# EdgeConv message passing with segment-max, residual and layernorm for a 6250-node graph: a full hand-synchronised kernel on five engines

A Trainium2 kernel in raw Bass, reviewed for correctness before it was run.

## The reference

~~~python
import numpy as np
import jax
import jax.numpy as jnp
def _softmax(x, axis=-1):
    return jax.nn.softmax(x, axis=axis)
def _gelu(x):
    return jax.nn.gelu(x, approximate=True)
def _silu(x):
    return jax.nn.silu(x)
def _sigmoid(x):
    return jax.nn.sigmoid(x)
def _layernorm(x, axis=-1, eps=1e-05):
    m = jnp.mean(x, axis=axis, keepdims=True)
    v = jnp.var(x, axis=axis, keepdims=True)
    return (x - m) / jnp.sqrt(v + eps)
def _scatter_add(tgt, idx, src, axis=0):
    return tgt.at[idx].add(src)
def _segment_sum(src, seg, n):
    return jax.ops.segment_sum(src, seg, n)
kernel_name = 'mk_gnn_resnorm_d1_gnn_r8_04a72b'
def setup_inputs(seed: int=0):
    np.random.seed(seed)
    _w = jnp.asarray
    def _rec_inputs():
        import jax
        import jax.numpy as jnp
        _gk = jax.random.key(seed)
        x = -0.0008691 + 1 * jax.random.normal(jax.random.fold_in(_gk, 1), (6250, 128), jnp.float32)
        _s = jax.random.randint(jax.random.fold_in(_gk, 2), (100000,), 0, 6250, jnp.int32)
        _d = jax.random.randint(jax.random.fold_in(_gk, 3), (100000,), 0, 6250, jnp.int32)
        _loop = jnp.arange(6250, dtype=jnp.int32)
        src = jnp.concatenate([_s, _d, _loop])
        dst = jnp.concatenate([_d, _s, _loop])
        _o = jnp.argsort(dst, stable=True)
        src = src[_o]
        dst = dst[_o]
        return (x, src, dst)
    x, src, dst = _rec_inputs()
    def _L0_gnn_setup():
        import jax, jax.numpy as jnp
        import numpy as np
        N_NODES = 1250
        N_EDGES = 80000
        IN_CH = 128
        OUT_CH = 128
        key = jax.random.key(seed)
        k1, k2, k3, k4 = jax.random.split(key, 4)
        x = jax.random.normal(k1, (N_NODES, IN_CH), dtype=jnp.float32)
        edge_index = jax.random.randint(k2, (2, N_EDGES), 0, N_NODES, dtype=jnp.int64)
        bound = 1.0 / np.sqrt(2 * IN_CH)
        W = jax.random.uniform(k3, (OUT_CH, 2 * IN_CH), dtype=jnp.float32, minval=-bound, maxval=bound)
        b = jax.random.uniform(k4, (OUT_CH,), dtype=jnp.float32, minval=-bound, maxval=bound)
        return {'x': x, 'W': W, 'b': b, 'edge_index': edge_index}
    _L0_gnn_all = _L0_gnn_setup()
    _L0_gnn_in = {k: v for k, v in _L0_gnn_all.items() if k in ('W', 'b')}
    del _L0_gnn_all
    return {'x': x, 'src': src, 'dst': dst, 'L0_gnn_W': _L0_gnn_in['W'], 'L0_gnn_b': _L0_gnn_in['b']}
def reference(x, src, dst, L0_gnn_W, L0_gnn_b):
    import jax
    import jax.numpy as jnp
    def _L0_gnn_ref(x, W, b, edge_index):
        import jax, jax.numpy as jnp
        import numpy as np
        N_NODES = 1250
        N_EDGES = 80000
        IN_CH = 128
        OUT_CH = 128
        src, dst = (edge_index[0], edge_index[1])
        x_i = x[dst]
        x_j = x[src]
        feat = jnp.concatenate([x_i, x_j - x_i], axis=-1)
        msg = feat @ W.T + b
        out = jax.ops.segment_max(msg, dst, num_segments=x.shape[0])
        return jnp.where(jnp.isfinite(out), out, 0.0)
    edge_index = jnp.stack([src, dst])
    x = _layernorm(x + _L0_gnn_ref(x, L0_gnn_W, L0_gnn_b, edge_index), axis=-1)
    return x
_drawn_inputs = setup_inputs
def setup_inputs(seed=0):
    import zlib
    import numpy as np
    out = dict(_drawn_inputs(seed))
    spreads = {}
    factors = {}
    for name, (base, spread) in spreads.items():
        noise = np.random.default_rng([zlib.crc32(name.encode()), seed]).standard_normal(out[name].shape)
        drawn = base * np.exp(spread * noise) if base else spread * noise
        out[name] = jnp.asarray(drawn.astype(out[name].dtype))
    for name, factor in factors.items():
        out[name] = (out[name] * factor).astype(out[name].dtype)
    return out
~~~

## The kernel

A first version; none has passed the check yet.

The kernel splits the edge linear layer into a node term A = x(W1−W2)ᵀ + b and a table B = xW2ᵀ, so that each message is A[dst] + B[src]. The sorted edges are laid out 1612 to a partition. B rows are gathered, and a running max that resets at segment starts is written to a DRAM history. One-hot matmuls count the edges per node to find each segment's last row, and a transposed scan repairs segments that cross partitions. The node maxima are then gathered, added to A and x with a finiteness mask, and layer-normalised in overlapped output chunks.

~~~python
from contextlib import ExitStack
import concourse.bass as bass
from concourse import mybir
P = 128
F32 = mybir.dt.float32
BF16 = mybir.dt.bfloat16
I32 = mybir.dt.int32
ALU = mybir.AluOpType
ACT = mybir.ActivationFunctionType
AX_X = mybir.AxisListType.X
HUGE = 3.0e38
ROUND = 12582912.0
FAR = float(1 << 20)
EPS = 1e-5
def largest_divisor(n, most):
    return max(d for d in range(1, most + 1) if n % d == 0)
def build(nc, x, src, dst, W, b, out):
    N, D = x.shape
    E, = src.shape
    HI = largest_divisor(N, P - 1)
    LO = N // HI
    EDGE_COLS = -(-E // P)
    LAST_COLS = E - (P - 1) * EDGE_COLS
    U = largest_divisor(EDGE_COLS // 2, 16)
    BLOCKS = EDGE_COLS // U
    PAIRS = BLOCKS // 2
    assert PAIRS * 2 * U == EDGE_COLS and 0 < LAST_COLS <= EDGE_COLS and D == P
    HISTORY_ROWS = P * EDGE_COLS
    GROUP = 4
    GROUPS = -(-LO // GROUP)
    CHUNK_GROUPS = [0, 2, 5, 8, 11, GROUPS]
    CHUNKS = len(CHUNK_GROUPS) - 1
    CHUNK_LO = [min(g * GROUP, LO) for g in CHUNK_GROUPS]
    OUT_LO = [0, 10, 20, 30, 38, 44, 48, LO]
    OUTS = len(OUT_LO) - 1
    OUT_W = max(OUT_LO[i + 1] - OUT_LO[i] for i in range(OUTS))
    HI_SPLIT = [(0, HI // 16 * 16), (HI // 16 * 16, HI)]
    EDGE_SPLIT = [(0, 112), (112, P - 1)]
    table = nc.dram_tensor("table", [N, D], F32, kind="Internal").ap()
    history = nc.dram_tensor("history", [HISTORY_ROWS + P, D], F32, kind="Internal").ap()
    history_cols = history[0:HISTORY_ROWS, :].rearrange("(p k) d -> p (k d)", p=P)
    x_rows = x.rearrange("(h l) d -> h (l d)", l=LO)
    table_rows = table.rearrange("(h l) d -> h (l d)", l=LO)
    out_rows = out.rearrange("(h l) d -> h (l d)", l=LO)
    with ExitStack() as ctx:
        def sb(name, shape, dt=F32):
            return ctx.enter_context(nc.sbuf_tensor(name, shape, dt))
        def ps(name, shape):
            return ctx.enter_context(nc.psum_tensor(name, shape, F32))
        def sem(name):
            return ctx.enter_context(nc.semaphore(name))
        x_sb = sb("x_sb", [P, LO, D])
        xT = sb("xT", [P, LO, HI])
        A = sb("A", [P, LO, D])
        M = sb("M", [P, LO, D])
        finite = sb("finite", [P, 2, OUT_W, D], I32)
        w_sb = sb("w_sb", [P, 2 * D])
        w_diff = sb("w_diff", [P, D])
        w2T = sb("w2T", [P, D])
        wdT = sb("wdT", [P, D])
        b_bc = sb("b_bc", [P, D])
        ident = sb("ident", [P, P])
        before = sb("before", [P, P])
        digit_i = sb("digit_i", [P, P], I32)
        digit = sb("digit", [P, P], BF16)
        zeros = sb("zeros", [P, P], BF16)
        eps = sb("eps", [P, 1])
        src_sb = sb("src_sb", [P, EDGE_COLS], I32)
        dst_i = sb("dst_i", [P, EDGE_COLS + 2], I32)
        dst_f = sb("dst_f", [P, EDGE_COLS + 2])
        change = sb("change", [P, EDGE_COLS + 1])
        col_i = sb("col_i", [P, EDGE_COLS], I32)
        work = sb("work", [P, EDGE_COLS])
        hi_bf = sb("hi_bf", [P, EDGE_COLS], BF16)
        lo_bf = sb("lo_bf", [P, EDGE_COLS], BF16)
        stage = [sb(f"stage{i}", [P, U], I32) for i in range(2)]
        rows = [sb(f"rows{i}", [P, U, D]) for i in range(2)]
        running = [sb(f"running{i}", [P, U, D]) for i in range(2)]
        hot_hi = [sb(f"hot_hi{i}", [P, U, HI], BF16) for i in range(2)]
        hot_lo = [sb(f"hot_lo{i}", [P, U, LO], BF16) for i in range(2)]
        count = sb("count", [P, LO])
        upto = sb("upto", [P, LO])
        rowsum = sb("rowsum", [P, 1])
        offset = sb("offset", [P, 1])
        end_idx = sb("end_idx", [P, LO], I32)
        nonempty = sb("nonempty", [P, LO])
        ones_lo = sb("ones_lo", [P, LO])
        flags = sb("flags", [P, 2])
        caps = sb("caps", [P, 2])
        full_bc = sb("full_bc", [P, P])
        full_capT = sb("full_capT", [P, P])
        first_end = sb("first_end", [P, 1])
        has_end = sb("has_end", [P, 1])
        base_i = sb("base_i", [P, 2], I32)
        base_f = sb("base_f", [P, 2])
        fix_from = sb("fix_from", [P, 1])
        fix_to = sb("fix_to", [P, 1])
        fix_from_i = sb("fix_from_i", [P, 1], I32)
        fix_to_i = sb("fix_to_i", [P, 1], I32)
        fix_rows = sb("fix_rows", [P, D])
        fixed = sb("fixed", [P, D])
        carryT = sb("carryT", [P, P + 1])
        stats = sb("stats", [P, LO, 6])
        mean_var = sb("mean_var", [P, LO, 2])
        std = sb("std", [P, LO])
        rstd = sb("rstd", [P, LO])
        shift = sb("shift", [P, LO])
        p_xT = [ps(f"p_xT{i}", [P, 512]) for i in range(2)]
        p_B = [ps(f"p_B{i}", [P, 512]) for i in range(2)]
        p_w = ps("p_w", [P, 512])
        p_count = ps("p_count", [P, 512])
        p_small = ps("p_small", [P, 512])
        p_carry = ps("p_carry", [P, 512])
        s_const = sem("s_const")
        s_x = [sem(f"s_x{c}") for c in range(CHUNKS)]
        s_w = sem("s_w")
        s_edges_clear = sem("s_edges_clear")
        s_edges = sem("s_edges")
        s_wdiff = sem("s_wdiff")
        s_pw = sem("s_pw")
        s_wT = sem("s_wT")
        s_pxT = sem("s_pxT")
        s_xT = sem("s_xT")
        s_pB = sem("s_pB")
        s_B = sem("s_B")
        s_pA = sem("s_pA")
        s_A = sem("s_A")
        s_table = sem("s_table")
        s_dve = sem("s_dve")
        s_fullbc = sem("s_fullbc")
        s_pfull = sem("s_pfull")
        s_staged = sem("s_staged")
        s_rows = [sem(f"s_rows{i}") for i in range(2)]
        s_steps = sem("s_steps")
        s_hot = sem("s_hot")
        s_counted = sem("s_counted")
        s_history = [sem(f"s_history{i}") for i in range(2)]
        s_rowsum = sem("s_rowsum")
        s_poffset = sem("s_poffset")
        s_ends = sem("s_ends")
        s_fix_read = sem("s_fix_read")
        s_pT = sem("s_pT")
        s_carryT = sem("s_carryT")
        s_pcarry = sem("s_pcarry")
        s_fixed = sem("s_fixed")
        s_fix_written = sem("s_fix_written")
        s_max = [sem(f"s_max{c}") for c in range(OUTS)]
        s_var = sem("s_var")
        s_std = sem("s_std")
        s_shift = sem("s_shift")
        s_normed = sem("s_normed")
        s_out = sem("s_out")
        block = ctx.enter_context(nc.Block())
        LAST = (BLOCKS - 1) % 2
        def group_lo(g):
            return g * GROUP, min((g + 1) * GROUP, LO)
        def chunk_of(g):
            return max(c for c in range(CHUNKS) if CHUNK_GROUPS[c] <= g)
        @block.sync
        def _(sp):
            sp.dma_start(w_sb[:, :], W).then_inc(s_w, 16)
            sp.dma_start(b_bc[:, :], b.rearrange("(a d) -> a d", a=1).to_broadcast([P, D])).then_inc(s_w, 16)
            for c in range(CHUNKS):
                for h0, h1 in HI_SPLIT:
                    sp.dma_start(x_sb[h0:h1, CHUNK_LO[c]:CHUNK_LO[c + 1], :],
                                 x_rows[h0:h1, CHUNK_LO[c] * D:CHUNK_LO[c + 1] * D]).then_inc(s_x[c], 16)
            sp.wait_ge(s_edges_clear, 3)
            src_main = src[0:(P - 1) * EDGE_COLS].rearrange("(p k) -> p k", k=EDGE_COLS)
            for p0, p1 in EDGE_SPLIT:
                sp.dma_start(src_sb[p0:p1, :], src_main[p0:p1, :]).then_inc(s_edges, 16)
            sp.dma_start(src_sb[P - 1:P, 0:LAST_COLS],
                         src[(P - 1) * EDGE_COLS:E].rearrange("(a k) -> a k", a=1)).then_inc(s_edges, 16)
            dst_main = dst[0:(P - 1) * EDGE_COLS].rearrange("(p k) -> p k", k=EDGE_COLS)
            dst_next = dst[EDGE_COLS:EDGE_COLS * P - EDGE_COLS].rearrange("(p k) -> p k", k=EDGE_COLS)
            for p0, p1 in EDGE_SPLIT:
                sp.dma_start(dst_i[p0:p1, 1:EDGE_COLS + 1], dst_main[p0:p1, :]).then_inc(s_edges, 16)
            sp.dma_start(dst_i[P - 1:P, 1:LAST_COLS + 1],
                         dst[(P - 1) * EDGE_COLS:E].rearrange("(a k) -> a k", a=1)).then_inc(s_edges, 16)
            sp.dma_start(dst_i[1:P, 0:1], dst_main[0:P - 1, EDGE_COLS - 1:EDGE_COLS],
                         allow_slow_non_contiguous=True).then_inc(s_edges, 16)
            sp.dma_start(dst_i[0:P - 2, EDGE_COLS + 1:EDGE_COLS + 2], dst_next[:, 0:1],
                         allow_slow_non_contiguous=True).then_inc(s_edges, 16)
            sp.dma_start(dst_i[P - 2:P - 1, EDGE_COLS + 1:EDGE_COLS + 2],
                         dst[(P - 1) * EDGE_COLS:(P - 1) * EDGE_COLS + 1].rearrange("(a k) -> a k", a=1)
                         ).then_inc(s_edges, 16)
            for c in range(CHUNKS):
                sp.wait_ge(s_B, CHUNK_GROUPS[c + 1])
                for h0, h1 in HI_SPLIT:
                    sp.dma_start(table_rows[h0:h1, CHUNK_LO[c] * D:CHUNK_LO[c + 1] * D],
                                 M[h0:h1, CHUNK_LO[c]:CHUNK_LO[c + 1], :]).then_inc(s_table, 16)
            def write_history(j, par):
                sp.wait_ge(s_steps, (j + 1) * U)
                sp.dma_start(history_cols[:, bass.ds(j * (U * D), U * D)],
                             running[par][:, :, :].rearrange("p u d -> p (u d)")).then_inc(s_history[par], 16)
            with sp.Fori(0, PAIRS) as i:
                for par in range(2):
                    write_history(i * 2 + par, par)
            for c in range(OUTS):
                l0, l1 = OUT_LO[c], OUT_LO[c + 1]
                sp.wait_ge(s_normed, l1)
                for h0, h1 in HI_SPLIT:
                    sp.dma_start(out_rows[h0:h1, l0 * D:l1 * D], M[h0:h1, l0:l1, :]).then_inc(s_out, 16)
            sp.wait_ge(s_out, 16 * len(HI_SPLIT) * OUTS)
        @block.gpsimd
        def _(pool):
            pool.memset(ident[:, :], 0.0).then_inc(s_const, 1)
            pool.memset(before[:, :], 0.0).then_inc(s_const, 1)
            pool.memset(src_sb[:, LAST_COLS:EDGE_COLS], 0).then_inc(s_edges_clear, 1)
            pool.memset(dst_i[:, LAST_COLS + 1:EDGE_COLS + 2], N).then_inc(s_edges_clear, 1)
            pool.memset(dst_i[:, 0:1], -1).then_inc(s_edges_clear, 1)
            pool.wait_ge(s_const, 2)
            pool.affine_select(out=ident[:, :], in_=ident[:, :], compare_op=ALU.not_equal, fill=1.0,
                               base=0, pattern=[[-1, P]], channel_multiplier=1).then_inc(s_const, 1)
            pool.affine_select(out=before[:, :], in_=before[:, :], compare_op=ALU.is_ge, fill=1.0,
                               base=0, pattern=[[-1, P]], channel_multiplier=1).then_inc(s_const, 1)
            pool.iota(digit_i[:, :], pattern=[[1, P]], base=0, channel_multiplier=0).then_inc(s_const, 1)
            pool.iota(col_i[:, :], pattern=[[1, EDGE_COLS]], base=0, channel_multiplier=0).then_inc(s_const, 1)
            pool.iota(base_i[:, 0:1], pattern=[[0, 1]], base=0, channel_multiplier=EDGE_COLS).then_inc(s_const, 1)
            pool.iota(base_i[:, 1:2], pattern=[[0, 1]], base=HISTORY_ROWS, channel_multiplier=1
                      ).then_inc(s_const, 1)
            pool.wait_ge(s_table, 16 * len(HI_SPLIT) * CHUNKS)
            def gather_rows(j, par, first):
                pool.wait_ge(s_staged, j + 1)
                if not first:
                    pool.wait_ge(s_steps, (j - 1) * U)
                for u in range(U):
                    pool.indirect_dma_start(
                        out=rows[par][:, u, :], out_offset=None, in_=table[:, :],
                        in_offset=bass.IndirectOffsetOnAxis(ap=stage[par][:, u:u + 1], axis=0),
                    ).then_inc(s_rows[par], 16)
            for par in range(2):
                gather_rows(par, par, True)
            with pool.Fori(1, PAIRS) as i:
                for par in range(2):
                    gather_rows(i * 2 + par, par, False)
            for par in range(2):
                pool.wait_ge(s_history[par], 16 * PAIRS)
            pool.wait_ge(s_ends, 1)
            pool.indirect_dma_start(
                out=fix_rows[:, :], out_offset=None, in_=history[:, :],
                in_offset=bass.IndirectOffsetOnAxis(ap=fix_from_i[:, 0:1], axis=0)).then_inc(s_fix_read, 16)
            pool.wait_ge(s_fixed, 1)
            pool.indirect_dma_start(
                out=history[:, :], out_offset=bass.IndirectOffsetOnAxis(ap=fix_to_i[:, 0:1], axis=0),
                in_=fixed[:, :], in_offset=None).then_inc(s_fix_written, 16)
            pool.wait_ge(s_fix_written, 16)
            for c in range(OUTS):
                for l in range(OUT_LO[c], OUT_LO[c + 1]):
                    pool.indirect_dma_start(
                        out=M[:, l, :], out_offset=None, in_=history[:, :],
                        in_offset=bass.IndirectOffsetOnAxis(ap=end_idx[:, l:l + 1], axis=0),
                    ).then_inc(s_max[c], 16)
        @block.scalar
        def _(act):
            for g in range(GROUPS):
                l0, l1 = group_lo(g)
                act.wait_ge(s_pB, g + 1)
                act.copy(M[0:HI, l0:l1, :].rearrange("p l d -> p (l d)"),
                         p_B[g % 2][0:HI, 0:(l1 - l0) * D]).then_inc(s_B, 1)
            def stage_block(j, i, par, first):
                if not first:
                    act.wait_ge(s_rows[par], i * (16 * U))
                act.copy(stage[par][:, :], src_sb[:, bass.ds(j * U, U)]).then_inc(s_staged, 1)
            act.wait_ge(s_edges, 16 * 9)
            for par in range(2):
                stage_block(par, 0, par, True)
            with act.Fori(1, PAIRS) as i:
                for par in range(2):
                    stage_block(i * 2 + par, i, par, False)
            for c in range(OUTS):
                l0, l1 = OUT_LO[c], OUT_LO[c + 1]
                act.wait_ge(s_var, c + 1)
                act.activation(std[0:HI, l0:l1], mean_var[0:HI, l0:l1, 1], ACT.Sqrt,
                               bias=eps[0:HI, 0:1]).then_inc(s_std, 1)
                act.wait_ge(s_shift, c + 1)
                for l in range(l0, l1):
                    act.activation(M[0:HI, l, :], x_sb[0:HI, l, :], ACT.Identity,
                                   scale=rstd[0:HI, l:l + 1], bias=shift[0:HI, l:l + 1]).then_inc(s_normed, 1)
        @block.tensor
        def _(pe):
            pe.wait_ge(s_const, 4)
            pe.wait_ge(s_wdiff, 1)
            pe.transpose(p_w[:, 0:D], w_sb[:, D:2 * D], ident[:, :]).then_inc(s_pw, 1)
            pe.transpose(p_w[:, D:2 * D], w_diff[:, :], ident[:, :]).then_inc(s_pw, 1)
            def transpose_x(g):
                l0, l1 = group_lo(g)
                for h in range(len(HI_SPLIT)):
                    pe.wait_ge(s_x[chunk_of(g)], 16 * len(HI_SPLIT))
                if g >= 2:
                    pe.wait_ge(s_xT, g - 1)
                for l in range(l0, l1):
                    mm = pe.transpose(p_xT[g % 2][:, (l - l0) * HI:(l - l0 + 1) * HI],
                                      x_sb[0:HI, l, :], ident[0:HI, 0:HI])
                mm.then_inc(s_pxT, 1)
            def project_B(g):
                l0, l1 = group_lo(g)
                pe.wait_ge(s_xT, g + 1)
                if g == 0:
                    pe.wait_ge(s_wT, 2)
                if g >= 2:
                    pe.wait_ge(s_B, g - 1)
                for l in range(l0, l1):
                    mm = pe.matmul(p_B[g % 2][0:HI, (l - l0) * D:(l - l0 + 1) * D], xT[:, l, :], w2T[:, :],
                                   start=True, stop=True)
                mm.then_inc(s_pB, 1)
            def project_A(g):
                l0, l1 = group_lo(g)
                if g < 2:
                    pe.wait_ge(s_B, GROUPS)
                else:
                    pe.wait_ge(s_A, g - 1)
                for l in range(l0, l1):
                    mm = pe.matmul(p_B[g % 2][0:HI, (l - l0) * D:(l - l0 + 1) * D], xT[:, l, :], wdT[:, :],
                                   start=True, stop=True)
                mm.then_inc(s_pA, 1)
            transpose_x(0)
            for g in range(GROUPS):
                if g + 1 < GROUPS:
                    transpose_x(g + 1)
                project_B(g)
            for g in range(GROUPS):
                project_A(g)
            pe.wait_ge(s_fullbc, 1)
            pe.transpose(p_small[:, 0:P], full_bc[:, :], ident[:, :]).then_inc(s_pfull, 1)
            pe.matmul(p_count[0:HI, 0:LO], zeros[:, 0:HI], zeros[:, 0:LO], start=True, stop=False,
                      skip_group_check=True)
            def count_block(j, par):
                pe.wait_ge(s_hot, (j + 1) * 2)
                for u in range(U):
                    mm = pe.matmul(p_count[0:HI, 0:LO], hot_hi[par][:, u, :], hot_lo[par][:, u, :],
                                   start=False, stop=False, skip_group_check=True)
                mm.then_inc(s_counted, 1)
            with pe.Fori(0, PAIRS) as i:
                for par in range(2):
                    count_block(i * 2 + par, par)
            pe.wait_ge(s_rowsum, 1)
            pe.matmul(p_small[0:HI, P:P + 1], before[0:HI, 0:HI], rowsum[0:HI, 0:1],
                      start=True, stop=True).then_inc(s_poffset, 1)
            pe.wait_ge(s_steps, EDGE_COLS)
            pe.transpose(p_carry[:, 0:P], running[LAST][:, U - 1, :], ident[:, :]).then_inc(s_pT, 1)
            pe.wait_ge(s_carryT, 1)
            pe.transpose(p_carry[:, P:2 * P], carryT[:, 0:P], ident[:, :]).then_inc(s_pcarry, 1)
        @block.vector
        def _(dve):
            done = [0]
            def chain(ins):
                done[0] += 1
                ins.then_inc(s_dve, 1)
                dve.wait_ge(s_dve, done[0])
            dve.memset(zeros[:, :], 0.0)
            dve.memset(eps[:, :], EPS)
            dve.memset(ones_lo[:, :], 1.0)
            dve.memset(end_idx[:, :], 0)
            dve.memset(carryT[:, 0:1], 0.0)
            chain(dve.memset(running[1][:, U - 1, :], 0.0))
            dve.wait_ge(s_w, 32)
            dve.tensor_tensor(w_diff[:, :], w_sb[:, 0:D], w_sb[:, D:2 * D], ALU.subtract).then_inc(s_wdiff, 1)
            dve.wait_ge(s_pw, 2)
            dve.tensor_copy(w2T[:, :], p_w[:, 0:D]).then_inc(s_wT, 1)
            dve.tensor_copy(wdT[:, :], p_w[:, D:2 * D]).then_inc(s_wT, 1)
            for g in range(GROUPS):
                l0, l1 = group_lo(g)
                dve.wait_ge(s_pxT, g + 1)
                dve.tensor_copy(xT[:, l0:l1, :].rearrange("p l h -> p (l h)"),
                                p_xT[g % 2][:, 0:(l1 - l0) * HI]).then_inc(s_xT, 1)
            dve.wait_ge(s_edges, 16 * 9)
            chain(dve.tensor_copy(dst_f[:, :], dst_i[:, :]))
            chain(dve.tensor_tensor(change[:, :], dst_f[:, 1:EDGE_COLS + 2], dst_f[:, 0:EDGE_COLS + 1],
                                    ALU.not_equal))
            dve.tensor_reduce(flags[:, 1:2], change[:, 0:EDGE_COLS], AX_X, ALU.max)
            dve.wait_ge(s_const, 8)
            chain(dve.tensor_copy(work[:, :], col_i[:, :]))
            chain(dve.scalar_tensor_tensor(out=work[:, :], in0=change[:, 1:EDGE_COLS + 1], scalar=-FAR,
                                           in1=work[:, :], op0=ALU.mult, op1=ALU.add))
            dve.tensor_reduce(first_end[:, :], work[:, :], AX_X, ALU.min)
            chain(dve.tensor_copy(flags[:, 0:1], change[:, 0:1]))
            chain(dve.memset(change[:, 0:1], 1.0))
            for t in (change, flags):
                o = caps if t is flags else change
                chain(dve.tensor_scalar(o[:, :], t[:, :], -2.0, 1.0, ALU.mult, ALU.add))
                chain(dve.tensor_scalar(o[:, :], o[:, :], HUGE, HUGE, ALU.mult, ALU.mult))
            dve.tensor_copy(full_bc[:, :], caps[:, 1:2].to_broadcast([P, P])).then_inc(s_fullbc, 1)
            chain(dve.tensor_copy(base_f[:, :], base_i[:, :]))
            chain(dve.tensor_scalar(has_end[:, :], first_end[:, :], 0.0, None, ALU.is_lt))
            chain(dve.scalar_tensor_tensor(out=first_end[:, :], in0=has_end[:, :], scalar=FAR,
                                           in1=first_end[:, :], op0=ALU.mult, op1=ALU.add))
            chain(dve.tensor_tensor(fix_from[:, :], first_end[:, :], base_f[:, 0:1], ALU.add))
            chain(dve.tensor_tensor(fix_to[:, :], fix_from[:, :], base_f[:, 1:2], ALU.subtract))
            chain(dve.scalar_tensor_tensor(out=fix_to[:, :], in0=fix_to[:, :], scalar=has_end[:, 0:1],
                                           in1=base_f[:, 1:2], op0=ALU.mult, op1=ALU.add))
            dve.tensor_copy(fix_from_i[:, :], fix_from[:, :])
            dve.tensor_copy(fix_to_i[:, :], fix_to[:, :])
            dst_own = dst_f[:, 1:EDGE_COLS + 1]
            dve.tensor_copy(digit[:, :], digit_i[:, :])
            chain(dve.tensor_scalar(work[:, :], dst_own, (LO - 1) / 2.0, 1.0 / LO, ALU.subtract, ALU.mult))
            chain(dve.tensor_scalar(work[:, :], work[:, :], ROUND, None, ALU.add))
            chain(dve.tensor_scalar(work[:, :], work[:, :], ROUND, None, ALU.subtract))
            dve.tensor_copy(hi_bf[:, :], work[:, :])
            chain(dve.scalar_tensor_tensor(out=lo_bf[:, :], in0=work[:, :], scalar=-float(LO), in1=dst_own,
                                           op0=ALU.mult, op1=ALU.add))
            for g in range(GROUPS):
                l0, l1 = group_lo(g)
                dve.wait_ge(s_pA, g + 1)
                dve.tensor_tensor(A[0:HI, l0:l1, :],
                                  p_B[g % 2][0:HI, 0:(l1 - l0) * D].rearrange("p (l d) -> p l d", d=D),
                                  b_bc[0:HI, :].unsqueeze(1).to_broadcast([HI, l1 - l0, D]),
                                  ALU.add).then_inc(s_A, 1)
            dve.wait_ge(s_pfull, 1)
            chain(dve.tensor_copy(full_capT[:, :], p_small[:, 0:P]))
            def one_hots(j, par, first):
                if not first:
                    dve.wait_ge(s_counted, j - 1)
                for hot, dig, width in ((hot_hi, hi_bf, HI), (hot_lo, lo_bf, LO)):
                    dve.tensor_tensor(hot[par][:, :, :],
                                      dig[:, bass.ds(j * U, U)].unsqueeze(2).to_broadcast([P, U, width]),
                                      digit[:, 0:width].unsqueeze(1).to_broadcast([P, U, width]),
                                      ALU.is_equal).then_inc(s_hot, 1)
            def fold(j, i, par, first):
                dve.wait_ge(s_rows[par], (i + 1) * (16 * U))
                if not first:
                    dve.wait_ge(s_history[par], i * 16)
                for u in range(U):
                    before_row = running[par][:, u - 1, :] if u else running[1 - par][:, U - 1, :]
                    if not (first and par == 0 and u == 0):
                        dve.wait_ge(s_steps, j * U + u)
                    dve.scalar_tensor_tensor(out=running[par][:, u, :], in0=before_row,
                                             scalar=change[:, bass.ds(j * U + u, 1)],
                                             in1=rows[par][:, u, :], op0=ALU.min, op1=ALU.max
                                             ).then_inc(s_steps, 1)
            for par in range(2):
                one_hots(par, par, True)
                fold(par, 0, par, True)
            with dve.Fori(1, PAIRS - 1) as i:
                for par in range(2):
                    one_hots(i * 2 + par, par, False)
                    fold(i * 2 + par, i, par, False)
            for par in range(2):
                one_hots(BLOCKS - 2 + par, par, False)
            fold(BLOCKS - 2, PAIRS - 1, 0, False)
            dve.wait_ge(s_counted, BLOCKS)
            chain(dve.tensor_copy(count[0:HI, :], p_count[0:HI, 0:LO]))
            chain(dve.tensor_tensor_scan(upto[0:HI, :], ones_lo[0:HI, :], count[0:HI, :], 0.0,
                                         ALU.mult, ALU.add))
            dve.tensor_copy(rowsum[0:HI, :], upto[0:HI, LO - 1:LO]).then_inc(s_rowsum, 1)
            dve.wait_ge(s_poffset, 1)
            chain(dve.tensor_copy(offset[0:HI, :], p_small[0:HI, P:P + 1]))
            chain(dve.tensor_scalar(upto[0:HI, :], upto[0:HI, :], offset[0:HI, 0:1], -1.0, ALU.add, ALU.add))
            chain(dve.tensor_scalar(end_idx[0:HI, :], upto[0:HI, :], 0.0, None, ALU.max))
            chain(dve.tensor_scalar(nonempty[0:HI, :], count[0:HI, :], 0.0, None, ALU.is_gt))
            chain(dve.tensor_scalar(nonempty[0:HI, :], nonempty[0:HI, :], 2.0, -1.0, ALU.mult, ALU.add))
            chain(dve.tensor_scalar(nonempty[0:HI, :], nonempty[0:HI, :], HUGE, HUGE, ALU.mult, ALU.mult))
            dve.tensor_tensor(A[0:HI, :, :], A[0:HI, :, :],
                              nonempty[0:HI, :].unsqueeze(2).to_broadcast([HI, LO, D]),
                              ALU.min).then_inc(s_ends, 1)
            fold(BLOCKS - 1, PAIRS - 1, 1, False)
            dve.wait_ge(s_pT, 1)
            dve.tensor_tensor_scan(carryT[:, 1:P + 1], full_capT[:, :], p_carry[:, 0:P], 0.0,
                                   ALU.min, ALU.max).then_inc(s_carryT, 1)
            dve.wait_ge(s_pcarry, 1)
            dve.wait_ge(s_fix_read, 16)
            dve.scalar_tensor_tensor(out=fixed[:, :], in0=p_carry[:, P:2 * P], scalar=caps[:, 0:1],
                                     in1=fix_rows[:, :], op0=ALU.min, op1=ALU.max).then_inc(s_fixed, 1)
            for c in range(OUTS):
                l0, l1 = OUT_LO[c], OUT_LO[c + 1]
                m, xs = M[0:HI, l0:l1, :], x_sb[0:HI, l0:l1, :]
                ok = finite[0:HI, c % 2, 0:l1 - l0, :]
                dve.wait_ge(s_max[c], 16 * (l1 - l0))
                chain(dve.tensor_tensor(m, m, A[0:HI, l0:l1, :], ALU.add))
                chain(dve.tensor_scalar(ok, m, 0.0, 0.0, ALU.mult, ALU.is_equal))
                chain(dve.tensor_tensor(m, m, xs, ALU.add))
                chain(dve.copy_predicated(xs, ok, m))
                for l in range(l0, l1):
                    s = dve.bn_stats(stats[0:HI, l, :], x_sb[0:HI, l, :])
                chain(s)
                for l in range(l0, l1):
                    s = dve.bn_aggr(mean_var[0:HI, l, :], stats[0:HI, l, :])
                s.then_inc(s_var, 1)
                dve.wait_ge(s_std, c + 1)
                chain(dve.reciprocal(rstd[0:HI, l0:l1], std[0:HI, l0:l1]))
                dve.scalar_tensor_tensor(out=shift[0:HI, l0:l1], in0=mean_var[0:HI, l0:l1, 0], scalar=-1.0,
                                         in1=rstd[0:HI, l0:l1], op0=ALU.mult, op1=ALU.mult).then_inc(s_shift, 1)
_INS = ['x', 'src', 'dst', 'L0_gnn_W', 'L0_gnn_b']
_OUTS = [((6250, 128), 'float32')]
def kernel(**inputs):
    import numpy as np
    import concourse.bacc as bacc
    from concourse.bass_utils import run_bass_kernel_spmd
    nc = bacc.Bacc("TRN2", target_bir_lowering=False, num_devices=1)
    arrays, args = {}, []
    for name in _INS:
        a = np.ascontiguousarray(inputs[name])
        arrays[f"in_{name}_dram"] = a
        args.append(nc.dram_tensor(f"in_{name}_dram", a.shape, mybir.dt.from_np(a.dtype), kind="ExternalInput").ap())
    for i, (shape, dtype) in enumerate(_OUTS):
        args.append(nc.dram_tensor(f"out_{i}_dram", shape, mybir.dt.from_np(np.dtype(dtype)), kind="ExternalOutput").ap())
    build(nc, *args)
    r = run_bass_kernel_spmd(nc, [arrays], core_ids=[0])
    return r.results[0]["out_0_dram"]
~~~

## The check

The check is the build for the chip, then a run in the instruction-level simulator with its race detector on. The run must end, and the outputs must be finite and agree with the reference within bounds. The ways it can end:

A. it passes
B. a data race: two accesses to the same memory (SBUF, PSUM or DRAM) that nothing orders, a PSUM bank conflict among them
C. a semaphore race: a wait that different increments can meet, or an increment or clear that is not ordered with a wait and can change what the wait sees
D. deadlock or hang: instructions wait on each other for ever, whether the build finds the cycle, the simulator stops, or the run times out
E. NaN or inf turns up in an output or on the way
F. wrong values: finite, but they differ from the reference by more than the check allows
G. a read of memory that was never written or still holds another tile's data, or an access out of bounds
H. the build refuses the kernel: no space, an operand or instruction that the hardware rules do not allow, or a check of the builder such as low-precision accumulation
I. the chip stops the program with an error

## The review, before the run

Sizes: HI=125, LO=50, EDGE_COLS=1612, LAST_COLS=1526, U=13, BLOCKS=124, PAIRS=62. SBUF comes to about 204,000 bytes per partition against roughly 208 KiB usable. PSUM uses all eight banks, one tensor each.

**Edge loading.** Pool memsets give `s_edges_clear` 3 before the DMAs overwrite those bytes. Nine DMAs raise `s_edges`, matching `16 * 9`. The pad in partition 127 has dst=N. It decodes to high digit 125, which no one-hot column matches, so pads are not counted.

**Projection.** `p_xT[g % 2]` is reused after `s_xT` g−1 and `p_B[g % 2]` after `s_B` g−1. `project_A` starts only after `s_B` reaches 13 and then follows `s_A`. No bank is written while another engine reads it. M is refilled only after Pool's wait of 160 on `s_table`.

**Main loop.**
- `rows[par]` is overwritten after `s_steps` (j−1)·13, which is exactly the end of fold j−2.
- `stage[par]` is rewritten after `s_rows[par]` i·208, when every gather reading it has landed.
- The next same-parity gathers need both the staging and the fold, so no later DMA can satisfy an earlier wait.
- `running[par]` is reused after `s_history[par]` i·16, and the history DMA waits for (j+1)·13 steps.
- Each fold step waits for the preceding step through `s_steps`.
- `hot_*[par]` is reused after `s_counted` j−1, and PE waits for `s_hot` 2(j+1).

**Tail and deadlock.** DVE peels blocks 122 and 123, so counts 122 to 124 can all be reached before `fold(BLOCKS - 1, ...)`. PE leaves its loop, serves `s_rowsum`, then waits for 1612 steps. Pool waits for both history semaphores at 992, then `s_ends`, `s_fixed` and `s_fix_written`. No cycle was found.

**Same-engine order.** `chain` guards direct dependencies. Unchained writes such as `hi_bf`, `digit` and `fix_to_i` are followed by a later chained completion or a cross-engine wait.

**Indices.**
- Edge number p·1612+k equals the history row, so prefix count minus one is the right end row.
- `before[p, j]` is 1 for p<j, giving an exclusive prefix. All integers stay below 2^24.
- Digit rounding has margin: fractions lie within ±0.49.
- The scatter targets are distinct rows, with a private dump row for any partition without an end.
- `end_idx` is zeroed on partitions 125–127.

**PSUM accumulation.** The zero matmul with `start=True` opens `p_count`, and all later ones use `start=False` in a bank nobody else writes. `p_small` and `p_carry` are reused only after DVE has read them.

**Least trusted place.** `tensor_scalar(o[:, :], o[:, :], HUGE, HUGE, ALU.mult, ALU.mult)` deliberately overflows to ±inf. As min caps these are harmless: min with −inf resets the max, and min with +inf passes it through. No inf reaches history or the output, since every node has a self-loop and every fold step ends with a max against a finite row.

`full_bc`, holding ±inf, also goes through `pe.transpose(p_small[:, 0:P], full_bc[:, :], ident[:, :])`. As an ordinary product this would give inf·0 = NaN, and the carries would be ruined. The Trainium skill (TensorE, PE-mode transpose) describes a matmul with a transpose mode on, and its PSUM page says transposes write the input dtype uncast. That points to data movement rather than arithmetic, but it does not settle how the simulator evaluates infinities. A simulator that refuses any non-finite intermediate would also stop here. Transposing the 0/1 flags and forming the caps afterwards would avoid the second risk, and finite caps would avoid both for these inputs.

**Builder.** Several DMAs pair a 3-D SBUF view with a 2-D DRAM view of equal element count. The accumulation is read without a stop, under `skip_group_check=True`. Both look intended, and there is some residual risk.

**Numerics.** max(B)+A equals max(A+B) up to rounding. The layernorm uses fp32 `bn_stats`, Sqrt with eps bias, and reciprocal.

Chances: A 56%, B 5%, C 2%, D 2%, E 22%, F 4%, G 1%, H 7%, I 1%.

Forecast: A

## The result

The version produced NaN or inf.

~~~text
NonfiniteError: caps has 16384 nonfinite elements, 100%
~~~

## The repair

A later version passed the same check. Against the failing version:

~~~diff
--- before.py
+++ after.py
@@ -8,7 +8,7 @@
 ALU = mybir.AluOpType
 ACT = mybir.ActivationFunctionType
 AX_X = mybir.AxisListType.X
-HUGE = 3.0e38
+F32_MAX = 3.4028234663852886e38
 ROUND = 12582912.0
 FAR = float(1 << 20)
 EPS = 1e-5
@@ -130,6 +130,7 @@
         s_fullbc = sem("s_fullbc")
         s_pfull = sem("s_pfull")
         s_staged = sem("s_staged")
+        s_go = sem("s_go")
         s_rows = [sem(f"s_rows{i}") for i in range(2)]
         s_steps = sem("s_steps")
         s_hot = sem("s_hot")
@@ -223,6 +224,7 @@
                 pool.wait_ge(s_staged, j + 1)
                 if not first:
                     pool.wait_ge(s_steps, (j - 1) * U)
+                pool.sem_inc(s_go, 1)
                 for u in range(U):
                     pool.indirect_dma_start(
                         out=rows[par][:, u, :], out_offset=None, in_=table[:, :],
@@ -378,7 +380,7 @@
             for t in (change, flags):
                 o = caps if t is flags else change
                 chain(dve.tensor_scalar(o[:, :], t[:, :], -2.0, 1.0, ALU.mult, ALU.add))
-                chain(dve.tensor_scalar(o[:, :], o[:, :], HUGE, HUGE, ALU.mult, ALU.mult))
+                chain(dve.tensor_scalar(o[:, :], o[:, :], F32_MAX, None, ALU.mult))
             dve.tensor_copy(full_bc[:, :], caps[:, 1:2].to_broadcast([P, P])).then_inc(s_fullbc, 1)
             chain(dve.tensor_copy(base_f[:, :], base_i[:, :]))
             chain(dve.tensor_scalar(has_end[:, :], first_end[:, :], 0.0, None, ALU.is_lt))
@@ -448,7 +450,7 @@
             chain(dve.tensor_scalar(end_idx[0:HI, :], upto[0:HI, :], 0.0, None, ALU.max))
             chain(dve.tensor_scalar(nonempty[0:HI, :], count[0:HI, :], 0.0, None, ALU.is_gt))
             chain(dve.tensor_scalar(nonempty[0:HI, :], nonempty[0:HI, :], 2.0, -1.0, ALU.mult, ALU.add))
-            chain(dve.tensor_scalar(nonempty[0:HI, :], nonempty[0:HI, :], HUGE, HUGE, ALU.mult, ALU.mult))
+            chain(dve.tensor_scalar(nonempty[0:HI, :], nonempty[0:HI, :], F32_MAX, None, ALU.mult))
             dve.tensor_tensor(A[0:HI, :, :], A[0:HI, :, :],
                               nonempty[0:HI, :].unsqueeze(2).to_broadcast([HI, LO, D]),
                               ALU.min).then_inc(s_ends, 1)
@@ -466,7 +468,9 @@
                 ok = finite[0:HI, c % 2, 0:l1 - l0, :]
                 dve.wait_ge(s_max[c], 16 * (l1 - l0))
                 chain(dve.tensor_tensor(m, m, A[0:HI, l0:l1, :], ALU.add))
-                chain(dve.tensor_scalar(ok, m, 0.0, 0.0, ALU.mult, ALU.is_equal))
+                chain(dve.tensor_scalar(ok, m, -F32_MAX, None, ALU.is_gt))
+                chain(dve.scalar_tensor_tensor(out=ok, in0=m, scalar=F32_MAX, in1=ok,
+                                               op0=ALU.is_lt, op1=ALU.mult))
                 chain(dve.tensor_tensor(m, m, xs, ALU.add))
                 chain(dve.copy_predicated(xs, ok, m))
                 for l in range(l0, l1):
~~~

## Which parts matter

Each of these was run through the same check:

- only the part of the repair at lines 133 to 133 (from `s_rows = [sem(f"s_rows{i}") for i in range(2)]`) of the failing version: produced NaN or inf, as before
- the repair without its part at lines 226 to 226 (from `for u in range(U):`) of the failing version: passed the check
- the repair without its part at lines 469 to 469 (from `chain(dve.tensor_scalar(ok, m, 0.0, 0.0, ALU.mult, ALU.is_equal))`) of the failing version: passed the check

## Why

The fault is the way the caps are made: `chain(dve.tensor_scalar(o[:, :], o[:, :], HUGE, HUGE, ALU.mult, ALU.mult))`, with `HUGE = 3.0e38`. The line before it turns a 0/1 flag into 1 or -1 with `-2.0, 1.0, ALU.mult, ALU.add`. The first multiply gives ±3.0e38, which fits in fp32. The second would give ±9e76, far above the fp32 maximum of about 3.4e38, so the result is ±inf. No data value avoids this: 0 gives +inf and 1 gives -inf, so every cap is infinite. That agrees with "100%".

The count in the message locates the stop. `caps` is `[P, 2]`, 256 elements, but the tool reports 16384, which is 128 × 128. The only 128 × 128 view of `caps` is in `dve.tensor_copy(full_bc[:, :], caps[:, 1:2].to_broadcast([P, P]))`. The complaint therefore fits this copy's input operand.

In Vector program order, `change` had already been given ±inf by the same loop, and `caps` had been written as 256 elements. Neither write is what the message reports. This suggests that the checker looks at operands as they are read, and that the copy is the first reader of an infinite value. `change` is first read as a cap in `fold`, later in the code. The exact rule of the checker is not shown.

The repair multiplies once by `F32_MAX`. The caps become ±3.4028234663852886e38 and stay finite. For the values here they do the same work. `min(previous, F32_MAX)` passes the running max through. `min(previous, -F32_MAX)` yields -F32_MAX, and the following max with the new row returns that row. The infinity is really gone, so this is a cure and not a silenced check.

`nonempty` is built by a second line of the same form. Every node has a self-loop, so every entry would have been +inf, and the next instruction reads it to cap `A`. The repair changes that line too. Which of the two multiply lines is needed on its own was not run. By the reasoning above, the second would have been the next place to stop.

The `s_go` semaphore has nothing to do with it. The part that declares it gave the same failure when applied alone. The repair without `pool.sem_inc(s_go, 1)` still passed, and nothing in the diff waits on it.

The new `ok` test is also not needed for this check, since the repair without it passed. It belongs with finite caps for another reason. The old test, `m * 0 == 0`, recognises an empty node only if the value it tests is not finite; with an infinite sentinel, inf · 0 is NaN. A finite -F32_MAX would pass the old test and be added to x. The new comparisons reject it. No node is empty here, so no run shows the difference.

The smallest repair that the evidence supports is the `F32_MAX` constant and the two multiply lines (not run as such). Dropping the second multiplier and keeping `HUGE` should also stay finite (not run).

The runs do not settle whether the transpose of `full_bc` would have turned infinities into NaN, because the simulation stopped before it.

## On a chip

Nothing shown settles whether a chip would suffer: the message is the simulator's objection to an infinite operand, and by the code a min with ±inf gives the intended result if the engine follows ordinary inf rules. One place of possible harm is `pe.transpose(p_small[:, 0:P], full_bc[:, :], ident[:, :])`: the Trainium skill (TensorE, PE-mode transpose) writes a transpose as `in.T @ identity` in a transpose mode, and if that is done as real products, inf · 0 gives NaN in the carries. No run shows which holds.

## The review in hindsight

The review named the cause. It singled out the `HUGE, HUGE` line as the least trusted place, said that it overflows to ±inf, and said that a simulator that refuses "any non-finite intermediate would also stop here". It still chose A and gave E 22%.

The step that went wrong is resting on "As min caps these are harmless" and "No inf reaches history or the output". Both hold for the values by ordinary inf rules, but they show only that history and the output stay finite. Case E also covers infinities on the way, and the code makes one with certainty: ±1 · 3.0e38 · 3.0e38 overflows for either flag.

The review also looked for the trouble at the transpose. The first instruction to read an infinite cap stands earlier, in the `full_bc` copy, and following `caps` to its first reader would have shown it.

One remark is wrong as well, if "the second risk" means the one named just before it, about non-finite intermediates. It said that transposing the 0/1 flags first "would avoid the second risk". `full_capT`, formed afterwards, and `change` would still be infinite. That change avoids only the transpose risk. Its other proposal, finite caps, is what the repair did.

## What to carry to other kernels

Work out every sentinel or mask constant in fp32, including the product of two immediates in one instruction, and treat an infinity made on purpose as a value that a checker may refuse even if no output holds it. For min/max caps over finite data, a single multiply of ±1 by the largest finite value can do the same job; check that nothing added to the capped value afterwards overflows. When a sentinel changes from infinite to finite, look again at every test that recognises it, because a test of the form `x * 0 == 0` rejects non-finite values and lets a finite sentinel through. Read the element count in a message against the operand views: here it pointed to a broadcast read and not to the tensor itself.
